# A change to a kernel

A Trainium2 kernel in raw Bass. Each change is traced through the code before it is run; then its result is given, and at the end why.

## The inputs

The reference program's inputs, by name, type and shape:

~~~text
x: float32 [1250, 1024]
src: int32 [21250]
dst: int32 [21250]
edge_type_8: int32 [21250]
edge_weight: float32 [21250]
L0_gnn_wenc: float32 [500, 1024]
L0_gnn_benc: float32 [500]
L0_gnn_wdec: float32 [1024, 500]
L0_gnn_bdec: float32 [1024]
L0_gnn_conv_weight: float32 [500, 500]
L0_gnn_lin_weight: float32 [500, 500]
L0_ffn_w1: float32 [4, 1024, 512]
L0_ffn_b1: float32 [4, 512]
L0_ffn_w2: float32 [4, 512, 1024]
L0_ffn_b2: float32 [4, 1024]
L0_ffn_wr: float32 [1024, 4]
L0_ffn_br: float32 [4]
L1_gnn_weight: float32 [8, 1024, 1024]
L1_gnn_root: float32 [1024, 1024]
L1_gnn_bias: float32 [1024]
L1_gnn_w_gate: float32 [2048, 1024]
L1_gnn_b_gate: float32 [1024]
L1_ffn_gate_w: float32 [8, 1024]
L1_ffn_gate_b: float32 [8]
L1_ffn_expert_bias: float32 [8]
L1_ffn_w1: float32 [8, 1024, 512]
L1_ffn_b1: float32 [8, 512]
L1_ffn_w2: float32 [8, 512, 1024]
L1_ffn_b2: float32 [8, 1024]
~~~

## The kernel

This version passes the check below. Parts that the changes do not touch are left out, as marked.

~~~python
from contextlib import ExitStack
import concourse.bass as bass
import numpy as np
from concourse import mybir
F32 = mybir.dt.float32
F32R = mybir.dt.float32r
BF16 = mybir.dt.bfloat16
I32 = mybir.dt.int32
U32 = mybir.dt.uint32
ALU = mybir.AluOpType
ACT = mybir.ActivationFunctionType
AX = mybir.AxisListType
P = 128
N_NODES = 1250
D = 1024
NT = -(-N_NODES // P)
NPAD = NT * P
LAST = N_NODES - (NT - 1) * P
KD = D // P
HALF = 512
EMB = 500
EMBP = 512
EMBC = EMBP - 8
KE = EMBP // P
N_EDGES = 21250
ET = -(-N_EDGES // P)
RING = 8
RING0 = 16
BATCH = 4
SCATTERED = 47
PAIRS = (N_EDGES + NT * (2 * P - 1)) // (2 * P)
SLOTS = 2 * PAIRS
RING1 = 5
CHANGE, END = 4, 8
def slot_steps(m):
    return (5, 7) if m == 0 else (0, 2, 4, 5, 7) if m % 3 == 0 else (1, 3, 5, 7)
SLOT_AT = [sum(len(slot_steps(i)) for i in range(m)) for m in range(NT + 1)]
UNIT_SLOTS = SLOT_AT[NT] + CHANGE
assert SLOTS % RING == 0 and 4 * UNIT_SLOTS + END - CHANGE == SLOTS
REL = 8
E0 = 4
HID = 512
KH = HID // P
E1 = 8
TSLOTS = -(-((N_NODES + E1 * (P - 1)) // P) // 2) * 2
EPS = 1e-5
RELBITS = 3
ROWSHIFT = 14
NOWHERE = float((1 << 20) + P - 1)
TOKG = [(0, 512), (512, 512), (1024, 256)]
MOEG = [(7, 3), (0, 4), (4, 3)]
MOE_POS = [0, 3, 7]
SUMROW = LAST
PERMUTED = ET - SCATTERED
LIN_AT = [8 + 16 * m for m in range(NT)]
UNIT_ENC, UNIT_CONVLIN, UNIT_DEC = 0, 1, 2
SPLIT_Y = 2 * E0 * len(MOEG)
SPLIT_ROOT = SPLIT_Y + 2 * REL
SPLIT_GATE = SPLIT_ROOT + 2
SPLIT_TOP = SPLIT_GATE + 2
T_LN1 = 0
T_AGG = T_LN1 + 2 * NT
T_LN2 = T_AGG + NT
T_LN3 = T_LN2 + 2 * NT
T_U = T_LN3 + 2 * NT
T_LN4 = T_U + 2 * NT
T_SLOT = T_LN4 + 2 * NT
A_ENC = 0
A_H2 = A_ENC + KE * len(TOKG)
A_LIN = A_H2 + NT
A_UP = A_LIN + NT
A_Y = A_UP + E0 * KH * len(MOEG)
V_PRE = 0
V_DEC = 1
V_ROUTE = V_DEC + 2 * NT
V_DOWN = V_ROUTE + len(TOKG) + 1
V_ROOT = V_DOWN + E0 * 2 * NT
V_GATE0 = V_ROOT + 2 * NT
V_GATE = V_GATE0 + 2 * NT
# ... lines 80 to 82 left out
V_SLOT = V_LIST2 + 1
O_Y = NT
O_MOE = O_Y + 2 * NT * REL
RAW_Y = 16 * 3 * E0 * len(MOEG)
FREE_Y = 13 * E0 * len(MOEG)
def halved(s):
    return s % 6 != 5
def halved_before(s):
    return s - s // 6
def build(nc, a, out):
    ctx = ExitStack()
    with ctx:
        def sb(name, shape, dt=F32):
            return ctx.enter_context(nc.sbuf_tensor(name, shape, dt))
        def sem(name):
            return ctx.enter_context(nc.semaphore(name))
        def dram(name, shape):
            return nc.dram_tensor(name, shape, F32, kind="Internal").ap()
# ... lines 101 to 115 left out
        def place(name, region, shape, dt=F32, skip=0):
            return nc.alloc_sbuf_tensor_at(name, shape, dt, offset=at[region] + 4 * skip)
        X = place("X", "x", [P, NT, D])
        XT = place("XT", "xt", [P, KD, NPAD])
        U = place("U", "u", [P, NT * D])
        W = place("W", "w", [P, 2, 8 * HALF])
        room = place("room", "room", [P, 4, D])
        rows_h2 = XT[:].rearrange("p k n -> p (k n)")[:, 0:RING0 * EMBP].rearrange("p (b n) -> p b n", n=EMBP)
        XN = place("XN", "xn", [P, 2, D])
        OS = place("OS", "os", [P, 4, HALF])
# ... lines 126 to 155 left out
        def scratch(n):
            used[0] += n
            assert used[0] <= KE * NPAD
            return lane[:, used[0] - n:used[0]]
# ... lines 160 to 179 left out
        ident = sb("ident", [P, P])
        before = sb("before", [P, P])
# ... lines 182 to 236 left out
        slot_exp = sb("slot_exp", [P, TSLOTS], I32)
        slot_new = sb("slot_new", [P, TSLOTS], I32)
        slot_tmp = sb("slot_tmp", [P, TSLOTS])
        b_dec = place("b_dec", "os", [P, D])[:]
# ... lines 241 to 245 left out
        tok_perm_val = place("tok_perm_val", "u", [P, NT, TSLOTS], F32R, skip=4 * D)
        tok_in_slot = U[:, 4 * D + HID:4 * D + HID + NT * TSLOTS].rearrange("p (t s) -> p t s", t=NT)
        slot_past = U[:, 5 * D:5 * D + TSLOTS * (E1 - 1)].rearrange("p (s g) -> p s g", g=E1 - 1)
        tok_rows = [place(f"tok_rows{i}", r, [P, D], skip=n) for i, (r, n) in enumerate((("u", 0), ("u", D), ("b2", 0), ("hot", 0)))]
        tok_xh = place("tok_xh", "u", [P, KD, P], F32R, skip=2 * D)
        tok_xl = place("tok_xl", "u", [P, KD, P], F32R, skip=3 * D)
        tok_h = U[:, 4 * D:4 * D + HID]
        tok_hh = [place(f"tok_hh{b}", "u", [P, KH, P], F32R, skip=n * D) for b, n in enumerate((5, 9))]
        tok_hl = [place(f"tok_hl{b}", "u", [P, KH, P], F32R, skip=n * D + HID) for b, n in enumerate((5, 9))]
        tok_b1 = U[:, 6 * D:7 * D].rearrange("p (b n) -> p b n", b=2)
        tok_b2 = U[:, 7 * D:9 * D].rearrange("p (b n) -> p b n", b=2)
        tok_w1h, tok_w1l = (place(f"tok_w1{x}", "xt", [P, KD, HID], F32R, skip=i * 8 * HALF) for i, x in enumerate("hl"))
        tok_w2h, tok_w2l = (place(f"tok_w2{x}", "w", [P, 2 * KH, HALF], F32R, skip=i * 8 * HALF) for i, x in enumerate("hl"))
        tok_raw1 = [place("tok_raw1_0", "room", [P, KD, HID]), place("tok_raw1_1", "x", [P, KD, HID])]
        tok_raw2 = [[place(f"tok_raw2_0{h}", "x", [P, KH, HALF], skip=(8 + 4 * h) * HALF) for h in range(2)],
                    [place("tok_raw2_10", "xt", [P, KH, HALF], skip=16 * HALF), place("tok_raw2_11", "xn", [P, KH, HALF])]]
# ... lines 262 to 264 left out
        pairs = [ctx.enter_context(nc.psum_tensor(f"pair{i}", [P, D], F32)) for i in range(4)]
        banks = [pairs[i // 2][:, (i % 2) * HALF:(i % 2 + 1) * HALF] for i in range(8)]
        a_bank, v_bank, t_bank = banks[0:2], banks[2:4], banks[4:6]
        sum_bank = [banks[2], banks[3], banks[6], banks[7]]
        list_bank = banks[6]
        sum_pair = [pairs[0], pairs[2], pairs[3]]
        perm_iota = banks[7][:, 0:SLOTS]
        sum_iota = banks[4][:, 0:P]
        up_bank, down_bank, tx_bank, th_bank = banks[0:2], banks[2:4], banks[4:6], banks[6]
        def sems(n, *names):
            return [[sem(f"{x}{i}") for i in range(n)] for x in names]
# ... lines 276 to 334 left out
        def rows_of(m):
            return P if m < NT - 1 else LAST
        def os_uses(k, n):
            return (n - k + 3) // 4
        @block.sync
        def _(sp):
# ... lines 341 to 343 left out
            for i in range(2):
                lo, hi = (0, 4) if i == 0 else (4, NT - 1)
                sp.dma_start(X[:, lo:hi, :], tiles[:, lo:hi, :]).then_inc(x_in[i], 16)
            sp.wait_ge(pad_zero, 1)
            sp.dma_start(X[0:LAST, NT - 1, :], a["x"][(NT - 1) * P:N_NODES, :]).then_inc(x_in[2], 16)
            def unit(u):
                return W[:, u % 2, :].rearrange("p (k n) -> p k n", k=8), w_in[u % 2]
            def wide(ap):
                return ap.rearrange("(k p) n -> p k n", p=P)
            w0, s0 = unit(UNIT_ENC)
            sp.dma_start(w0, wide(a["encT"])).then_inc(s0, 16)
            w1, s1 = unit(UNIT_CONVLIN)
            sp.dma_start(w1, wide(a["convlin"])).then_inc(s1, 16)
            for dst, src in (
                (b_enc[:], a["b_enc"]), (b_up[:], a["b_up"]), (b2_rows[:], a["L0_ffn_b2"]),
# ... lines 359 to 375 left out
            with sp.Fori(0, E0) as e:
                for g in range(len(MOEG)):
                    i = len(MOEG) * e + g
                    sp.wait_ge(wl_ready, 16 * i + 1)
                    src = a["L0_ffn_w1"][bass.ds(e, 1), :, :].rearrange("e (k p) n -> p (e k) n", p=P)
                    sp.dma_start(raw[:], src).then_inc(raw_in, 16)
                    sp.wait_ge(wl_ready, 16 * i + 9)
                    for h in range(2):
                        src = a["L0_ffn_w2"][bass.ds(e, 1), :, h * HALF:(h + 1) * HALF].rearrange("e (k p) n -> p (e k) n", p=P)
                        sp.dma_start(raw[:, h * KH:(h + 1) * KH, :], src).then_inc(raw_in, 16)
            def relation(r, h):
                src = a["L1_gnn_weight"][bass.ds(r, 1), :, h * HALF:(h + 1) * HALF]
                sp.dma_start(raw[:], src.rearrange("r (k p) n -> p (r k) n", p=P)).then_inc(raw_in, 16)
            sp.wait_ge(wl_ready, 8 * SPLIT_Y + 1)
# ... lines 390 to 406 left out
            def next_unit(j, src):
                sp.wait_ge(w_free, FREE_Y + 7 * (2 * REL + j) - 3)
                sp.dma_start(unit_raw[:, 0:4, :], wide(src[0:4 * P, :])).then_inc(unit_in[0], 16)
                sp.wait_ge(v_full, V_ROOT + j * NT)
                sp.dma_start(unit_raw[:, 4:8, :], wide(src[4 * P:8 * P, :])).then_inc(unit_in[1], 16)
            def gate0_out_tile(n):
                h, m = divmod(n, NT)
                sp.wait_ge(v_read, V_GATE0 + n + 1)
                sp.dma_start(gate0_dram[m * P:(m + 1) * P, h * HALF:(h + 1) * HALF], OS[:, n % 2, :]).then_inc(gate0_out[n % 2], 16)
# ... lines 416 to 431 left out
            def store_x4(m):
                sp.dma_start(x3_dram[m * P:(m + 1) * P, :], X[:, m, :]).then_inc(x4_stored, 16)
# ... lines 434 to 443 left out
            def weights(new, loads, arrived):
                sp.sem_inc(sp_turn, 1)
                with sp.If(new != 0):
                    for dst, src in loads:
                        sp.dma_start(dst, src).then_inc(arrived, 16)
                with sp.Else():
                    sp.sem_inc(arrived, 16 * len(loads))
            def slot_words(s):
                at = slice(s, s + 1) if isinstance(s, int) else bass.ds(s, 1)
                return (sp.value_load(slot_exp[0:1, at], min_val=0, max_val=E1 - 1),
                        sp.value_load(slot_new[0:1, at], min_val=0, max_val=1))
            def load_w1(e, new, b):
                weights(new, [(tok_raw1[b][:], a["L1_ffn_w1"][bass.ds(e, 1), :, :].rearrange("e (k p) n -> p (e k) n", p=P))], tok_w1_in[b])
            def load_w2(e, new, b):
                weights(new, [(tok_raw2[b][h][:], a["L1_ffn_w2"][bass.ds(e, 1), :, h * HALF:(h + 1) * HALF].rearrange("e (k p) n -> p (e k) n", p=P))
                              for h in range(2)], tok_w2_in[b])
            def load_b1(e, b):
                sp.dma_start(tok_b1[:, b, :], a["L1_ffn_b1"][bass.ds(e, 1), :].rearrange("e n -> (e n)").partition_broadcast(P)).then_inc(tok_b1_in[b], 16)
            def load_b2(e, b):
                sp.dma_start(tok_b2[:, b, :], a["L1_ffn_b2"][bass.ds(e, 1), :].rearrange("e n -> (e n)").partition_broadcast(P)).then_inc(tok_b2_in[b], 16)
            sp.wait_ge(mixed_ready, NT)
            sp.dma_start(tok_raw1[0][:], a["L1_ffn_w1"][0].rearrange("(k p) n -> p k n", p=P)).then_inc(tok_w1_in[0], 16)
# ... lines 466 to 491 left out
        def _(pool):
# ... lines 493 to 502 left out
            pool.wait_ge(iota_done, 3)
            pool.memset(ident[:], 0.0).then_inc(iota_done, 1)
            pool.wait_ge(iota_done, 4)
            pool.affine_select(out=ident[:], in_=ident[:], compare_op=ALU.not_equal, fill=1.0, base=0,
                               pattern=[[-1, P]], channel_multiplier=1).then_inc(iota_done, 1)
            pool.memset(room[:], 0.0).then_inc(room_zero, 1)
            pool.wait_ge(list_zero, 16)
            pool.wait_ge(scatter_ready, 1)
            for n, t in enumerate(range(ET - SCATTERED, ET)):
                if n:
                    pool.wait_ge(perm_done, n * (PERMUTED - 8) // SCATTERED)
                pool.indirect_dma_start(list_dram, bass.IndirectOffsetOnAxis(ap=e_at[:, t:t + 1], axis=0),
                                        e_rec[:, t, :], None).then_inc(scattered, 16)
            pool.wait_ge(list_ready, 1)
            for k in range(4):
                pool.wait_ge(os_out[k], 16 * os_uses(k, NT))
            for s in range(SLOTS):
                if s >= RING0:
                    pool.wait_ge(slot_summed, s + 1)
                pool.indirect_dma_start(rows_h2[:, s % RING0, :], None, h2_dram,
                                        bass.IndirectOffsetOnAxis(ap=l_src[:, s:s + 1], axis=0)
                                        ).then_inc(rows_in[s % RING0], 16)
            pool.wait_ge(inv_stored, 16)
            pool.wait_ge(a_full, A_Y + 1)
            inv_rows = inv_dram.rearrange("n (r o) -> (n r) o", o=1)
            with pool.Fori(0, SLOTS // RING) as i:
                pool.tensor_copy(at_ring[:, 0, :], l_inv_at[:, bass.ds(RING * i, RING)]).then_inc(at_ready, 1)
                pool.wait_ge(at_ready, i + 1)
                pool.sem_inc(issued, 1)
                for k in range(RING):
                    pool.indirect_dma_start(inv_ring[:, k:k + 1], None, inv_rows,
                                            bass.IndirectOffsetOnAxis(ap=at_ring[:, 0, k:k + 1], axis=0)
                                            ).then_inc(inv_in, 16)
                pool.wait_ge(inv_in, 16 * RING * (i + 1))
                pool.sem_inc(issued, 1)
                pool.tensor_copy(l_inv[:, bass.ds(RING * i, RING)], inv_ring[:, :]).then_inc(inv_kept, 1)
                pool.wait_ge(inv_kept, i + 1)
                pool.sem_inc(issued, 1)
# ... lines 541 to 551 left out
            for s in range(SLOTS):
                if s >= RING1:
                    pool.wait_ge(slot_summed, RING0 + SLOTS + s - RING1 + 1)
                pool.indirect_dma_start(rows_y[s % RING1][:], None, y_rows,
                                        bass.IndirectOffsetOnAxis(ap=l_row8[:, s:s + 1], axis=0)
                                        ).then_inc(y_in[s % RING1], 16)
            pool.wait_ge(tok_list_ready, 1)
            pool.wait_ge(xn_stored, 16 * NT)
            pool.wait_ge(x4_stored, 16 * NT)
            def gather(dst, table, s, arrived):
                pool.indirect_dma_start(dst, None, table, bass.IndirectOffsetOnAxis(ap=tok_list[:, s:s + 1], axis=0)
                                        ).then_inc(arrived, 16)
            def scatter(s):
                pool.wait_ge(tok_out_ready, 2 * s + 4)
                pool.indirect_dma_start(out, bass.IndirectOffsetOnAxis(ap=tok_put[:, s:s + 1], axis=0), tok_out[s % 2][:], None,
                                        bounds_check=N_NODES - 1, oob_is_err=False).then_inc(out_done[s % 2], 16)
            for s in range(4):
# ... lines 569 to 588 left out
        def _(pe):
            mm = nc.tensor.matmul
            pe.sem_inc(slot_summed, RING0)
            def unit(u, wide=8):
                return W[:, u % 2, :].rearrange("p (k n) -> p k n", k=wide)
            def uses(u):
                return u // 2 + 1
            def transpose4(n, blocks):
                pe.wait_ge(t_read, n - 1) if not isinstance(n, int) or n >= 2 else None
                for j, blk in enumerate(blocks):
                    last = nc.tensor.transpose(t_bank[t_slot(n)][:, j * P:(j + 1) * P], blk, ident[:])
                return last.then_inc(t_full, 1)
            def t_slot(n):
                return n % 2
            def transpose_x(base):
                for m in range(NT):
                    pe.wait_ge(xn_ready, (base_ln[base]) * NT + m + 1)
                    row = last_rows[m] if base == T_LN4 else XN[:, m % 2, :]
                    for j in range(2):
                        transpose4(base + 2 * m + j, [row[:, (4 * j + q) * P:(4 * j + q + 1) * P] for q in range(4)])
# ... lines 609 to 614 left out
            def permute(t, k, first=False, final=False):
                pe.wait_ge(perm_ready, t + 1)
                mm(list_bank[:, 0:2 * SLOTS], perm_lane[:, k, :], perm_val[:, k, :],
                   start=first, stop=final).then_inc(perm_done, 1)
            column = iter(range(PERMUTED))
            def next_column():
                t = next(column, None)
                if t is not None:
                    permute(t, t % 4, first=(t == 0), final=(t == PERMUTED - 1))
# ... lines 624 to 642 left out
            def from_h(base, k0, tiles=range(NT), between=lambda: None):
                for m in tiles:
                    q = base + m
                    pe.wait_ge(a_read, q - 1)
                    for k in range(KE):
                        last = mm(a_bank[q % 2][:], hT[:, k, m * P:(m + 1) * P], w[:, k0 + k, :],
                                  start=(k == 0), stop=(k == KE - 1))
                        if k == KE - 1:
                            last.then_inc(a_full, 1)
                        between()
# ... lines 653 to 678 left out
            def route(q, products, n, rows):
                for g, (lo, cnt) in enumerate(TOKG):
                    pe.wait_ge(v_read, q + g - 1)
                    for k in range(KD):
                        for i, (weights, xT) in enumerate(products):
                            last = mm(v_bank[(q + g) % 2][0:n, 0:cnt], weights[:, k, :], xT[:, k, lo:lo + cnt],
                                      start=(k + i == 0), stop=(k == KD - 1 and i == len(products) - 1))
                    last.then_inc(v_full, 1)
                pe.wait_ge(v_read, q + len(TOKG))
                for m in range(NT):
                    last = nc.tensor.transpose(v_bank[(q + len(TOKG)) % 2][:, m * 8:m * 8 + n], rows[0:n, m * P:(m + 1) * P], ident[0:n, 0:n])
                last.then_inc(v_full, 1)
            transpose_x(T_LN2)
# ... lines 692 to 694 left out
            def expert(e, sum_constants=False):
                for g, (m0, tiles) in enumerate(MOEG):
# ... lines 697 to 711 left out
                    for m in range(tiles):
                        rows = slice(m * P, (m + 1) * P)
                        for h in range(2):
# ... lines 715 to 717 left out
                            for k in range(KH):
                                piece = h * KH + k
                                if m == 0:
                                    pe.wait_ge(wl_ready, 16 * i + (8 + piece + 2))
                                    if h == 0:
                                        pe.wait_ge(hidden_ready, KH * i + (k + 1))
                                mm(o, hh[:, k, rows], wh[:, piece, :], start=(k == 0), stop=False)
                                mm(o, hl[:, k, rows], wh[:, piece, :], start=False, stop=False)
                                last = mm(o, hh[:, k, rows], wl[:, piece, :], start=False, stop=(k == KH - 1))
                                if m == tiles - 1 and k < KH - 1:
                                    last.then_inc(w_free, 1)
# ... lines 729 to 758 left out
            def sum_slot(s):
# ... lines 760 to 764 left out
                if halved(s):
# ... lines 766 to 771 left out
                    for h in range(2):
                        cols = slice(h * HALF, (h + 1) * HALF)
                        done = mm(o[:, cols], hot_s, low[:, cols], start=False, stop=last)
                else:
                    pe.wait_ge(hot_inv_ready, s // 6 + 1)
                    pe.wait_ge(y_in[s % RING1], 16 * (s // RING1 + 1))
# ... lines 778 to 782 left out
            for j in range(4):
                for m in range(NT):
# ... lines 785 to 787 left out
                    for k in range(KD):
# ... lines 789 to 797 left out
                        if k in slot_steps(m):
                            sum_slot(UNIT_SLOTS * j + SLOT_AT[m] + slot_steps(m).index(k))
                for s in range(CHANGE if j < 3 else END):
                    sum_slot(UNIT_SLOTS * j + SLOT_AT[NT] + s)
            pe.wait_ge(agg_ready, 2)
            def transpose_u(m):
                for j in range(2):
                    transpose4(T_U + 2 * m + j, [u_rows[:, m, (4 * j + q) * P:(4 * j + q + 1) * P] for q in range(4)])
# ... lines 806 to 813 left out
                    for k in range(KD):
                        if m == 0:
                            pe.wait_ge(gate_l_ready, 8 * h + k + 1)
                        o = v_bank[q % 2]
                        mm(o, uh[:, m % 2, k, :], gate_h[h][:, k, :], start=(k == 0), stop=False)
                        mm(o, ul[:, m % 2, k, :], gate_h[h][:, k, :], start=False, stop=False)
                        last = mm(o, uh[:, m % 2, k, :], gate_l[h][:, k, :], start=False, stop=(k == KD - 1))
                    last.then_inc(v_full, 1)
            pe.wait_ge(consts_in, 16 * 8)
            for m in range(NT + 1):
                if m < NT:
                    pe.wait_ge(xn_ready, 3 * NT + m + 1)
                    for j in range(2):
                        transpose4(T_LN4 + 2 * m + j, [last_rows[m][:, (4 * j + q) * P:(4 * j + q + 1) * P] for q in range(4)])
                for g, (lo, cnt) in enumerate(TOKG):
                    if (lo + cnt) // P == m:
                        pe.wait_ge(t_read, T_LN4 + 2 * m)
                        pe.wait_ge(v_read, V_ROUTE2 + g - 1)
                        for k in range(KD):
                            last = mm(v_bank[(V_ROUTE2 + g) % 2][0:E1, 0:cnt], w_route2[:, k, :], XT[:, k, lo:lo + cnt],
                                      start=(k == 0), stop=(k == KD - 1))
                        last.then_inc(v_full, 1)
            pe.wait_ge(v_read, V_ROUTE2 + len(TOKG))
            for m in range(NT):
                last = nc.tensor.transpose(v_bank[(V_ROUTE2 + len(TOKG)) % 2][:, m * 8:m * 8 + E1], score_rows2[0:E1, m * P:(m + 1) * P], ident[0:E1, 0:E1])
            last.then_inc(v_full, 1)
            pe.wait_ge(counts_ready, 2)
            pe.wait_ge(v_read, V_PRE2 - 1)
            b = v_bank[V_PRE2 % 2]
            mm(b[:, 0:E1], before[:], pre[:, 1, 0:E1], start=True, stop=True)
            mm(b[:, 16:16 + E1], ones[:], pre[:, 1, 0:E1], start=True, stop=True).then_inc(v_full, 1)
            pe.wait_ge(tok_perm_ready, 1)
            pe.wait_ge(v_read, V_LIST2 - 1)
            for t in range(NT):
                last = mm(v_bank[V_LIST2 % 2][:, 0:TSLOTS], tok_perm_lane[:, t, :], tok_perm_val[:, t, :],
                          start=(t == 0), stop=(t == NT - 1))
            last.then_inc(v_full, 1)
            def transpose_rows(s):
                pe.wait_ge(tok_rows_in[s % 4], 16 * (s // 4 + 1))
                for j in range(2):
                    for q in range(4):
                        last = nc.tensor.transpose(tx_bank[j][:, q * P:(q + 1) * P], tok_rows[s % 4][:, (4 * j + q) * P:(4 * j + q + 1) * P], ident[:])
                    last.then_inc(tx_full, 1)
            def up(s, b):
                pe.wait_ge(tx_read, 2 * s + 2)
                o = up_bank[b]
                for k in range(KD):
                    pe.wait_ge(tok_w1l_ready, 8 * s + (k + 2))
                    mm(o, tok_xh[:, k, :], tok_w1h[:, k, :], start=(k == 0), stop=False)
                    mm(o, tok_xl[:, k, :], tok_w1h[:, k, :], start=False, stop=False)
                    last = mm(o, tok_xh[:, k, :], tok_w1l[:, k, :], start=False, stop=(k == KD - 1))
                last.then_inc(up_full, 1)
            def transpose_h(s, first=False):
                pe.wait_ge(tok_h_ready, s + 1)
                if not first:
                    pe.wait_ge(tok_hl_ready, s)
                for q in range(KH):
                    last = nc.tensor.transpose(th_bank[:, q * P:(q + 1) * P], tok_h[:, q * P:(q + 1) * P], ident[:])
                last.then_inc(th_full, 1)
            def down(s, b):
                pe.wait_ge(tok_hl_ready, s + 1)
                for h in range(2):
                    pe.wait_ge(tok_out_ready, 2 * s + h + 1)
                    o = down_bank[h]
                    for k in range(KH):
                        piece = h * KH + k
                        pe.wait_ge(tok_w2l_ready, 8 * s + (piece + 2))
                        mm(o, tok_hh[b][:, k, :], tok_w2h[:, piece, :], start=(k == 0), stop=False)
                        mm(o, tok_hl[b][:, k, :], tok_w2h[:, piece, :], start=False, stop=False)
                        last = mm(o, tok_hh[b][:, k, :], tok_w2l[:, piece, :], start=False, stop=(k == KH - 1))
                    last.then_inc(down_full, 1)
            pe.wait_ge(t_read, T_SLOT)
            pe.wait_ge(tok_list_ready, 1)
            transpose_rows(0)
            for s in range(TSLOTS):
                up(s, s % 2)
                if s + 1 < TSLOTS:
                    transpose_rows(s + 1)
                transpose_h(s, first=(s == 0))
                if s > 0:
                    down(s - 1, (s - 1) % 2)
            down(TSLOTS - 1, (TSLOTS - 1) % 2)
        @block.scalar
        def _(act):
            def copy(dst, src, func=ACT.Copy, **kw):
                return nc.scalar.activation(dst, src, func, **kw)
            def take_xT(base):
                for m in range(NT):
                    for j in range(2):
                        n = base + 2 * m + j
                        act.wait_ge(t_full, n + 1)
                        copy(XT[:, 4 * j:4 * j + 4, m * P:(m + 1) * P],
                             t_bank[n % 2][:].rearrange("p (q n) -> p q n", q=4)).then_inc(t_read, 1)
            def roots(n):
                act.wait_ge(stats_ready, n)
                nc.scalar.activation(std[:], mv[:, :, 1], ACT.Sqrt, bias=eps[:]).then_inc(std_ready, 1)
            roots(1)
            take_xT(T_LN1)
            act.wait_ge(consts_in, 16 * 8)
            for g, (lo, n) in enumerate(TOKG):
                for c in range(KE):
                    q = A_ENC + g * KE + c
                    act.wait_ge(a_full, q + 1)
                    nc.scalar.activation(hT[:, c, lo:lo + n], a_bank[q % 2][:, 0:n], ACT.Sigmoid,
                                         bias=b_enc[:, c:c + 1]).then_inc(a_read, 1)
            for m in range(NT):
                q, k = A_H2 + m, m % 4
                act.wait_ge(a_full, q + 1)
                if m >= 4:
                    act.wait_ge(os_out[k], 16 * (m // 4))
                copy(OS[:, k, :], a_bank[q % 2][:]).then_inc(a_read, 1)
                act.wait_ge(a_read, q + 1)
                act.dma_start(h2_dram[m * P:(m + 1) * P, :], OS[:, k, :]).then_inc(os_out[k], 16)
            for s in range(SLOTS):
                if s % BATCH == 0:
                    act.wait_ge(hot1_ready, s // BATCH + 1)
                copy(hot[:, s % RING, :], hot1[:, s % RING, :], scale=l_w[:, s:s + 1]).then_inc(hot_ready, 1)
            act.wait_ge(inv_ready, 1)
            act.dma_start(inv_dram.rearrange("(m p) r -> p m r", p=P), count[:]).then_inc(inv_stored, 16)
# ... lines 933 to 936 left out
            def take_high(base):
                for n in range(base, base + 2 * NT):
                    m, j = divmod(n - base, 2)
                    act.wait_ge(t_full, n + 1)
                    copy(xh[:, 4 * j:4 * j + 4, m * P:(m + 1) * P],
                         t_bank[n % 2][:].rearrange("p (q n) -> p q n", q=4)).then_inc(xh_ready, 1)
            def piece_h(k):
                copy(wh[:, k, :], raw[:, k, :]).then_inc(wh_ready, 1)
# ... lines 945 to 953 left out
            with act.Fori(0, E0) as e:
                for g, (m0, tiles) in enumerate(MOEG):
                    i = len(MOEG) * e + g
                    for c in range(KH):
# ... lines 958 to 964 left out
                        nc.scalar.activation(h_raw[:, c, 0:tiles * P], a_bank[(A_UP + c) % 2][:, 0:tiles * P], ACT.Gelu,
                                             bias=b_up[:, bass.ds(KH * e + c, 1)]).then_inc(a_read, 1)
                    piece_h(KD - 1)
                    act.wait_ge(raw_in, 48 * i + 64)
                    for k in range(KD):
                        h, k4 = divmod(k, KH)
                        if k4 < KH - 1:
                            act.wait_ge(w_free, 13 * i + (7 + h * (KH - 1) + k4 + 1))
                        else:
                            act.wait_ge(v_full, 2 * NT * e + (V_DOWN + 2 * (MOE_POS[g] + tiles - 1) + h + 1))
                        piece_h(k)
            roots(3)
            take_high(T_LN3)
            def split_h(u, full, group):
                act.wait_ge(raw_in, 16 * u + (RAW_Y + 16))
                for k in range(KD):
                    if k < KD - 1:
                        act.wait_ge(w_free, 7 * u + (FREE_Y - 7 + k + 1))
                    else:
                        act.wait_ge(full, group)
                    piece_h(k)
            with act.Fori(0, REL) as r:
                for h in range(2):
                    for m in range(NT):
# ... lines 989 to 996 left out
                        act.wait_ge(a_read, 2 * NT * r + (A_Y + j + 1))
                        act.dma_start(y_dram[m * P:(m + 1) * P, bass.ds(r, 1), h * HALF:(h + 1) * HALF],
                                      OS[:, k:k + 1, :]).then_inc(os_out[k], 16)
            act.wait_ge(inv_listed, 1)
# ... lines 1001 to 1031 left out
            for m in range(NT):
                act.wait_ge(xn_ready, 3 * NT + m + 1)
                act.dma_start(xn_dram[m * P:(m + 1) * P, :], last_rows[m]).then_inc(xn_stored, 16)
                for j in range(2):
                    n = T_LN4 + 2 * m + j
                    act.wait_ge(t_full, n + 1)
                    copy(XT[:, 4 * j:4 * j + 4, m * P:(m + 1) * P],
                         t_bank[n % 2][:].rearrange("p (q n) -> p q n", q=4)).then_inc(t_read, 1)
            new_regs = [act.alloc_register(f"act_new{k}") for k in range(2)]
            def new_experts(s):
                at = slice(s, s + 2) if isinstance(s, int) else bass.ds(s, 2)
                act.reg_load(new_regs, slot_new[0:1, at])
                return [act.snap(r, min_val=0, max_val=1) for r in new_regs]
            def rows_high(s):
                for j in range(2):
                    act.wait_ge(tx_full, 2 * s + (j + 1))
                    copy(tok_xh[:, 4 * j:4 * j + 4, :], tx_bank[j][:].rearrange("p (q n) -> p q n", q=4)).then_inc(tok_xh_ready, 1)
            def hidden_high(s, b):
                act.wait_ge(th_full, s + 1)
                copy(tok_hh[b][:, :, :], th_bank[:].rearrange("p (q n) -> p q n", q=4), ACT.Relu).then_inc(tok_hh_ready, 1)
            def w1_high(b):
                for k in range(KD):
                    copy(tok_w1h[:, k, :], tok_raw1[b][:, k, :]).then_inc(tok_w1h_ready, 1)
            def w2_high(b):
                for k in range(2 * KH):
                    copy(tok_w2h[:, k, :], tok_raw2[b][k // KH][:, k % KH, :]).then_inc(tok_w2h_ready, 1)
            def if_new(new, work, b, ready):
                act.sem_inc(act_turn, 1)
                with act.If(new != 0):
                    work(b)
                with act.Else():
                    act.sem_inc(ready, 8)
# ... lines 1064 to 1076 left out
            with act.Fori(0, TSLOTS // 2 - 1) as i:
                for b in (1, 0):
# ... lines 1079 to 1082 left out
                    if_new(next_new, w1_high, 1 - b, tok_w1h_ready)
                    act.wait_ge(tok_w2_in[b], 32 * i + (32 if b else 64))
                    act.wait_ge(down_full, 4 * i + 2 * (2 - b))
                    if_new(new, w2_high, b, tok_w2h_ready)
            last_s = TSLOTS - 1
            act.reg_load(new_regs[0:1], slot_new[0:1, last_s:last_s + 1])
            new = act.snap(new_regs[0], min_val=0, max_val=1)
            hidden_high(last_s, 1)
            act.wait_ge(tok_w2_in[1], 32 * (TSLOTS // 2))
# ... lines 1092 to 1094 left out
        def _(dve):
            v = nc.vector
            steps = [0]
            def link(ins):
                steps[0] += 1
                ins.then_inc(dve_step, 1)
                dve.wait_ge(dve_step, steps[0])
            def ln_stats(m):
                for h in range(2):
                    last = v.bn_stats(stats[:, m % 2, h, :], X[:, m, h * HALF:(h + 1) * HALF])
                link(last)
                return v.bn_aggr(mv[:, m, :], stats[:, m % 2, :, :].rearrange("p a b -> p (a b)"))
            def second_part(low, high, n, ready):
                dve.wait_ge(*ready)
                v.tensor_tensor(low, t_bank[n % 2][:].rearrange("p (q n) -> p q n", q=4), high.bitcast(F32),
                                ALU.subtract).then_inc(t_read, 1)
            def x_low(m, base):
                for j in range(2):
                    part = (slice(None), slice(4 * j, 4 * j + 4), slice(m * P, (m + 1) * P))
                    second_part(xl[part], xh[part], base + 2 * m + j, (xh_ready, base + 2 * m + j - T_LN2 + 1))
            def normalise(n, base, kept=False, split=False):
                dve.wait_ge(std_ready, n)
                link(v.reciprocal(rstd[:], std[:]))
                for m in range(NT):
                    if m >= 2 and not kept:
                        dve.wait_ge(t_full, base + 2 * m - 2)
                    row = last_rows[m] if kept else XN[:, m % 2, :]
                    v.tensor_scalar(row, X[:, m, :], mv[:, m, 0:1], rstd[:, m:m + 1],
                                    ALU.subtract, ALU.mult).then_inc(xn_ready, 1)
# ... lines 1124 to 1127 left out
            def keep_scores(q, n, rows):
                for g, (lo, cnt) in enumerate(TOKG):
                    dve.wait_ge(v_full, q + g + 1)
                    v.tensor_copy(rows[0:n, lo:lo + cnt], v_bank[(q + g) % 2][0:n, 0:cnt]).then_inc(v_read, 1)
# ... lines 1132 to 1161 left out
            def slot_groups(out_i, tmp, n, groups):
                link(v.tensor_scalar(tmp, iota_free[:, 0:n], pre[:, 5, 0:1], None, ALU.is_ge))
                for g in range(1, groups):
                    link(v.scalar_tensor_tensor(tmp, iota_free[:, 0:n], pre[:, 5, g:g + 1], tmp, ALU.is_ge, ALU.add))
                link(v.tensor_scalar(out_i, tmp, float(groups - 1), None, ALU.min))
# ... lines 1167 to 1182 left out
            def first_ln():
                for m in range(NT):
                    if m in (0, 4, NT - 1):
                        dve.wait_ge(x_in[(0, 4, NT - 1).index(m)], 16)
                    last = ln_stats(m)
                last.then_inc(stats_ready, 1)
                normalise(1, T_LN1)
# ... lines 1190 to 1206 left out
            def permute(t, k, first=False):
                if not first:
                    dve.wait_ge(perm_done, t - 3)
                col = (lambda ap: ap[:, t:t + 1]) if isinstance(t, int) else (lambda ap: ap[:, bass.ds(t, 1)])
                v.tensor_scalar(perm_lane[:, k, :], perm_iota[:, 0:P], col(e_lane), None, ALU.is_equal)
                v.tensor_scalar(perm_val[:, k, 0:SLOTS], perm_iota, col(e_slot), col(e_pack), ALU.is_equal, ALU.mult)
                v.tensor_scalar(perm_val[:, k, SLOTS:2 * SLOTS], perm_iota, col(e_slot), col(e_w), ALU.is_equal,
                                ALU.mult).then_inc(perm_ready, 1)
# ... lines 1215 to 1230 left out
            def make_hots(lo):
                col = lambda ap: ap[:, lo:lo + BATCH]
                ks = slice(lo % RING, lo % RING + BATCH)
                def wide(ap, n):
                    return ap.unsqueeze(2).broadcast_to([P, BATCH, n])
                def iota(n):
                    return sum_iota[:, 0:n].unsqueeze(1).broadcast_to([P, BATCH, n])
                v.tensor_tensor(hotr[:, ks, :], iota(REL), wide(col(l_rel), REL), ALU.is_equal)
                v.tensor_tensor(hot1[:, ks, :], iota(P), wide(col(l_row), P), ALU.is_equal).then_inc(hot1_ready, 1)
            tile_regs = [dve.alloc_register(f"tile{k}") for k in range(BATCH)]
            def add_slots(lo):
                regs = [tile_regs[s % BATCH] for s in range(lo, lo + BATCH)]
                dve.reg_load(regs, l_tile[0:1, lo:lo + BATCH])
                tiles = [dve.snap(r, min_val=0, max_val=NT - 1) for r in regs]
                for s, t in zip(range(lo, lo + BATCH), tiles):
                    dve.wait_ge(slot_summed, RING0 + s + 1)
                    if s > 0:
                        dve.wait_ge(slot_added, s)
                    v.tensor_tensor(agg[:, bass.ds(t, 1), :], sum_bank[s % 4][:].rearrange("p (o n) -> p o n", o=1),
                                    agg[:, bass.ds(t, 1), :], ALU.add).then_inc(slot_added, 1)
            dve.wait_ge(t_read, T_LN1 + 2 * NT)
            link(v.tensor_copy(sum_iota, iota_free[:, 0:P]))
# ... lines 1253 to 1316 left out
            def piece_l(unit, k):
                dve.wait_ge(wh_ready, 8 * unit + (k + 1))
                v.tensor_tensor(wl[:, k, :], raw[:, k, :], wh[:, k, :].bitcast(F32), ALU.subtract).then_inc(wl_ready, 1)
            for k in range(KD):
                piece_l(0, k)
            def expert(e, final=False):
                def column(ap, at):
                    return ap[:, at:at + 1] if final else ap[:, bass.ds(at, 1)]
                def finish(m):
                    for h in range(2):
                        cols = slice(h * HALF, (h + 1) * HALF)
                        last = v.tensor_tensor(X[:, m, cols], X[:, m, cols], pairs[3][:, cols], ALU.add)
                    link(last)
                    return ln_stats(m)
# ... lines 1331 to 1377 left out
            def split_l(u):
                for k in range(KD):
                    piece_l(u, k)
            with dve.Fori(0, REL) as r:
                for h in range(2):
                    split_l(2 * r + (SPLIT_Y + h + 1))
            pair_regs = [dve.alloc_register(f"pair_tile{k}") for k in range(BATCH)]
            def pair_tiles(lo):
                dve.reg_load(pair_regs, l_tile[0:1, lo:lo + BATCH])
                return [dve.snap(r, min_val=0, max_val=NT - 1) for r in pair_regs[0::2]]
            def serve(s):
                if s % BATCH == 0:
# ... lines 1390 to 1395 left out
                if halved(s):
                    n = halved_before(s)
                    dve.wait_ge(high_ready, n + 1)
                    v.scalar_tensor_tensor(low_y[s % RING1][:], rows_y[s % RING1][:], l_inv[:, s:s + 1],
                                           high_y[n % 3][:].bitcast(F32), ALU.mult, ALU.subtract).then_inc(low_ready, 1)
                else:
                    if s >= 6:
                        dve.wait_ge(slot_summed, RING0 + SLOTS + s - 5)
                    v.tensor_scalar(hot_inv[:], iota_free[:, 0:P], l_row[:, s:s + 1], l_inv[:, s:s + 1],
                                    ALU.is_equal, ALU.mult).then_inc(hot_inv_ready, 1)
            def add_pair(p, tile, evicted):
                dve.wait_ge(slot_summed, RING0 + SLOTS + 2 * p + 2)
                dve.wait_ge(slot_added, SLOTS + p)
                dve.wait_ge(v_read, V_ROOT + evicted)
                v.tensor_tensor(u_rows[:, bass.ds(tile, 1), :], sum_pair[p % 3][:].rearrange("p (o n) -> p o n", o=1),
                                u_rows[:, bass.ds(tile, 1), :], ALU.add).then_inc(slot_added, 1)
            def evict(q, added):
                j, m = divmod(q, NT)
# ... lines 1414 to 1416 left out
                if j < 2:
                    dve.wait_ge(slot_added, SLOTS + added)
                    v.tensor_tensor(u_rows[:, m, cols], o[:], u_rows[:, m, cols], ALU.add).then_inc(v_read, 1)
                else:
                    n = q - 2 * NT
                    if n >= 2:
                        dve.wait_ge(gate0_out[n % 2], 16 * (n // 2))
                    v.tensor_tensor(OS[:, n % 2, :], o[:], b_gate[:, cols], ALU.add).then_inc(v_read, 1)
            AHEAD = 3
            tiles = {}
            def step(s, evicted):
                if s % BATCH == 2:
                    tiles[0], tiles[1] = pair_tiles(s - 2)
                if s % 2 == 0 and s > 0:
                    add_pair((s - 2) // 2, tiles[((s - 2) // 2) % 2], min(evicted, 2 * NT))
                if s + AHEAD < SLOTS:
                    serve(s + AHEAD)
# ... lines 1434 to 1440 left out
            for j in range(4):
                for m in range(NT):
                    for i in range(len(slot_steps(m))):
                        s = UNIT_SLOTS * j + SLOT_AT[m] + i
                        step(s, j * NT + m - (i < 1 and m > 0))
                        if i == 0 and m > 0:
                            evict(j * NT + m - 1, s // 2)
                for i in range(CHANGE if j < 3 else END):
                    s = UNIT_SLOTS * j + SLOT_AT[NT] + i
                    step(s, (j + 1) * NT - (i < 1))
# ... lines 1451 to 1459 left out
            def gate_low(k):
                dve.wait_ge(gate_h_ready, k + 1)
                h, k8 = divmod(k, KD)
                v.tensor_tensor(gate_l[h][:, k8, :], gate_raw[h][:, k8, :], gate_h[h][:, k8, :].bitcast(F32), ALU.subtract).then_inc(gate_l_ready, 1)
            def u_low(m):
                for j in range(2):
                    part = (slice(None), m % 2, slice(4 * j, 4 * j + 4), slice(None))
                    second_part(ul[part], uh[part], T_U + 2 * m + j, (uh_ready, 2 * m + j + 1))
# ... lines 1468 to 1494 left out
            def first_w1_low(pieces):
                for k in pieces:
                    dve.wait_ge(tok_w1h_ready, k + 1)
                    v.tensor_tensor(tok_w1l[:, k, :], tok_raw1[0][:, k, :], tok_w1h[:, k, :].bitcast(F32),
                                    ALU.subtract).then_inc(tok_w1l_ready, 1)
# ... lines 1500 to 1523 left out
            link(v.tensor_copy(slot_exp[:], slot_tmp[:]))
            v.memset(slot_new[:, 0:1], 1)
            link(v.tensor_tensor(slot_new[:, 1:TSLOTS], slot_exp[:, 1:TSLOTS], slot_exp[:, 0:TSLOTS - 1], ALU.not_equal))
            v.sem_inc(slot_exp_ready, 1)
            v.sem_inc(tok_out_ready, 2)
# ... lines 1529 to 1547 left out
            v.sem_inc(tok_list_ready, 1)
            dve_news = [dve.alloc_register(f"dve_new{k}") for k in range(2)]
            def new_experts(s):
                at = slice(s, s + 2) if isinstance(s, int) else bass.ds(s, 2)
                dve.reg_load(dve_news, slot_new[0:1, at])
                return [dve.snap(r, min_val=0, max_val=1) for r in dve_news]
            def rows_low(s):
                for j in range(2):
                    part = (slice(None), slice(4 * j, 4 * j + 4), slice(None))
                    dve.wait_ge(tok_xh_ready, 2 * s + (j + 1))
                    v.tensor_tensor(tok_xl[part], tx_bank[j][:].rearrange("p (q n) -> p q n", q=4), tok_xh[part].bitcast(F32),
                                    ALU.subtract).then_inc(tx_read, 1)
            def hidden_rows(s, i, b):
                dve.wait_ge(tok_b1_in[b], 16 * i + 16)
                dve.wait_ge(up_full, s + 1)
                v.tensor_tensor(tok_h[:], up_bank[b][:], tok_b1[:, b, 0:HID], ALU.add).then_inc(tok_h_ready, 1)
            def hidden_low(s, b):
                dve.wait_ge(tok_hh_ready, s + 1)
                v.scalar_tensor_tensor(tok_hl[b][:, :, :], th_bank[:].rearrange("p (q n) -> p q n", q=4), 0.0,
                                       tok_hh[b][:, :, :].bitcast(F32), ALU.max, ALU.subtract).then_inc(tok_hl_ready, 1)
            def w1_low(s, b):
                for k in range(KD):
                    dve.wait_ge(tok_w1h_ready, 8 * s + (k + 1))
                    v.tensor_tensor(tok_w1l[:, k, :], tok_raw1[b][:, k, :], tok_w1h[:, k, :].bitcast(F32),
                                    ALU.subtract).then_inc(tok_w1l_ready, 1)
            def w2_low(s, b):
                for k in range(2 * KH):
                    dve.wait_ge(tok_w2h_ready, 8 * s + (k + 1))
                    v.tensor_tensor(tok_w2l[:, k, :], tok_raw2[b][k // KH][:, k % KH, :], tok_w2h[:, k, :].bitcast(F32),
                                    ALU.subtract).then_inc(tok_w2l_ready, 1)
            def if_new(new, work, s, b, ready):
                dve.sem_inc(dve_turn, 1)
                with dve.If(new != 0):
                    work(s, b)
                with dve.Else():
                    dve.sem_inc(ready, 8)
            def out_rows(s, b):
                dve.wait_ge(tok_xb_ready, s + 1)
                dve.wait_ge(tok_out_free, s + 1)
                for h in range(2):
                    cols = slice(h * HALF, (h + 1) * HALF)
                    dve.wait_ge(down_full, 2 * s + (h + 1))
                    v.tensor_tensor(tok_out[b][:, cols], down_bank[h][:], tok_x[b][:, cols], ALU.add).then_inc(tok_out_ready, 1)
# ... lines 1591 to 1615 left out
def kernel(**inputs):
# ... lines 1617 to 1619 left out
    def padded(a, shape, fill=0):
        return np.pad(a, [(0, n - m) for n, m in zip(shape, a.shape)], constant_values=fill)
# ... lines 1622 to 1635 left out
    aps = {k: nc.dram_tensor(f"in_{k}", v.shape, mybir.dt.from_np(v.dtype), kind="ExternalInput").ap() for k, v in arrays.items()}
    out = nc.dram_tensor("out", (N_NODES, D), F32, kind="ExternalOutput").ap()
# ... lines 1638 to 1641 left out
~~~

## The check

Each version is built for the chip and then run in the instruction-level simulator with its race detector on. The run must end, and the outputs must be finite and agree with the reference within bounds. A version can fail by a data race, a semaphore race, a deadlock, NaN or inf, wrong values, a read of memory that it has not written, or a refusal by the build. The simulator fills memory that was never written with NaN and refuses most reads of bytes that still belong to an earlier tile.

## Change 1, to the kernel above

~~~diff
--- before.py
+++ after.py
@@ -856,12 +856,17 @@
                     last.then_inc(tx_full, 1)
             def up(s, b):
                 pe.wait_ge(tx_read, 2 * s + 2)
+                (breg,) = pe_regs
+                pe.reg_load([breg], slot_new[0:1, 0:1])
+                r = pe.snap(breg, min_val=0, max_val=1)
+                w1 = W[:].rearrange("p b (k n) -> p (b k) n", n=HID)
                 o = up_bank[b]
                 for k in range(KD):
                     pe.wait_ge(tok_w1l_ready, 8 * s + (k + 2))
                     mm(o, tok_xh[:, k, :], tok_w1h[:, k, :], start=(k == 0), stop=False)
                     mm(o, tok_xl[:, k, :], tok_w1h[:, k, :], start=False, stop=False)
                     last = mm(o, tok_xh[:, k, :], tok_w1l[:, k, :], start=False, stop=(k == KD - 1))
+                    mm(banks[7], ident[:], W[:, bass.ds(r, 1), k * HID:(k + 1) * HID].rearrange("p o n -> p (o n)"), start=(k == 0), stop=(k == KD - 1))
                 last.then_inc(up_full, 1)
             def transpose_h(s, first=False):
                 pe.wait_ge(tok_h_ready, s + 1)
@@ -884,6 +889,7 @@
                     last.then_inc(down_full, 1)
             pe.wait_ge(t_read, T_SLOT)
             pe.wait_ge(tok_list_ready, 1)
+            pe_regs = [pe.alloc_register("pe_new")]
             transpose_rows(0)
             for s in range(TSLOTS):
                 up(s, s % 2)
~~~

### Trace

1. The diff, in order.
   - `up`: adds `pe.reg_load([breg], slot_new[0:1, 0:1])` and a snap bounded to 0..1. It also adds `w1`, a view of `W`, which nothing uses.
   - `up`, inside the k loop: adds a matmul with stationary `ident`, moving `W[:, bass.ds(r, 1), k*HID:(k+1)*HID]` and output `banks[7]`. It carries no increment and no wait.
   - Before the slot loop: adds `pe_regs`, one register named `pe_new`.

2. Value of r. DVE runs `v.memset(slot_new[:, 0:1], 1)`. The following `link`ed write covers columns 1 to TSLOTS-1 only, so column 0 keeps 1. DVE then increments `tok_list_ready`, and PE waits for 1 before any `up`. The load is therefore ordered after the memset, and r = 1 on every trip. The bound 0..1 matches the two halves of `W`.

3. Shapes. `W` is [128, 2, 4096] fp32, and the slice is [128, 1, 512], flattened to [128, 512]. With k = 7 the columns are 3584..4095, inside the half. `ident` is [128, 128] fp32, so both operands are fp32 in SBUF. The output is 512 fp32, exactly one bank. `w1` merges b and k with steps 4096 = 8*512, so the view is regular.

4. Does `banks[7]` collide with anything? In the slot loop `up_bank` is banks 0 and 1, `down_bank` 2 and 3, `tx_bank` 4 and 5, and `th_bank` 6. The group starts at k = 0 and stops at k = 7, alone in its bank. The start flag clears bits of that bank only, so the interleaved groups in `up_bank` survive. Older users were `perm_iota`, `sum_bank[3]` and `pairs[3]`. The DVE reads printed for them precede `tok_list_ready` in its program. No printed line puts another engine on bank 7 during the slots.

5. Who owns the bytes of `W[:, 1, :]` in this phase? `tok_w2h, tok_w2l` are placed in region "w" with skip `i * 8 * HALF`, i.e. 0 and 4096 words. `W` sits at the same offset, and half 1 is words 4096..8191. So `W[:, 1, k*512:(k+1)*512]` is exactly `tok_w2l[:, k, :]`. DVE writes it in `w2_low`: `v.tensor_tensor(tok_w2l[:, k, :], ...)` with `.then_inc(tok_w2l_ready, 1)`.

6. Is the new read ordered with those writes? `up(s)` waits on `tx_read`, `2*s+2`, and on `tok_w1l_ready`, `8*s + (k+2)`. Neither is `tok_w2l_ready`, which on PE only `down` waits for.
   - PE order is up(0), rows(1), h(0), up(1), rows(2), h(1), down(0), up(2), and so on. `up(s+1)` precedes `down(s)`.
   - Slot s's second weights are gated on ACT by `down_full`, `4*i + 2*(2-b)`. Taking i = 0, b = 1, the slot is s = 1 and the value is 2, so down(0) is done. ACT then runs `w2_high` for slot 1 and DVE follows with `w2_low(1, 1)`.
   - After down(0), PE goes straight to `up(2)`. It reads half 1 while DVE may be writing it for slot 1.

7. Could `tok_w1l_ready` order them by chance? For `up(2)` the waits are 18 to 25, met by `w1_low` for slot 2. ACT does `if_new(next_new, w1_high, 1 - b, ...)` before the `down_full` wait and before `w2_high`. The DVE loop body is left out. If it keeps ACT's order, `w1_low(2)` comes before `w2_low(1)`, and the waits of `up(2)` are met before those writes begin. The reverse DVE order would close this gap where slot 2 is new, but no printed line shows it.

8. Middle trip, s = 8: the writes for slot 8 start after down(7), and PE's next work is `up(9)`; the same overlap occurs. TSLOTS = 18, so the last overlap is slot 16's writes against `up(17)`. Writes happen only when `slot_new` is nonzero. With 8 experts over 18 slots, changes after slot 0 are expected. Slot 0 is always new, and `up(1)` also has no wait on `tok_w2l_ready`.

9. Does the write see the read finished in the other direction? Slot s's writes follow down(s-1), hence follow `up(s)`. Only `up(s+1)` is exposed. The engines run independently, so nothing else orders them.

10. Weighing. The result in bank 7 is never read, so values stay right, and earlier contents of `W` are finite. Register, shape and bank close. What remains is PE reading `tok_w2l` bytes against DVE's `w2_low`, with only the unseen DVE order able to close it. The forecast is a data race on `W[:, 1, :]`.

Verdict before the run: it fails with a data race (chance of passing: 6 in 100).

### Result

The version read memory that it had not written, or went out of bounds.

~~~text
RuntimeError: Attempt to read data for sbuf tensor W_52 (id: 10) accessed memory that's potentially conflicting with
  - tok_w2l_117 (line 117, 
~~~

## Trying a fix

The message says that a read through `W` met bytes that conflict with `tok_w2l`; the rest, with any further tensors, is cut off. Step 5 has the overlap: `tok_w2l` lies at word 4096 of region "w", which is `W[:, 1, :]`, and r = 1. The added matmul in `up` set this off. It names the older tensor `W` for bytes that now belong to `tok_w2l`, so a wait alone would not cure it. The place is wrong too: `up` waits for nothing of `tok_w2l_ready`. A repair has to read through `tok_w2l`, after its pieces are written and before they are rewritten. `down` offers both: it waits for each piece, and its `down_full` gates the next `w2_high`. A new `tok_w2l_ready` wait in `up(s + 1)` could deadlock if DVE waits for `up_full` first.

~~~diff
--- before.py
+++ after.py
@@ -857,8 +857,4 @@
             def up(s, b):
                 pe.wait_ge(tx_read, 2 * s + 2)
-                (breg,) = pe_regs
-                pe.reg_load([breg], slot_new[0:1, 0:1])
-                r = pe.snap(breg, min_val=0, max_val=1)
-                w1 = W[:].rearrange("p b (k n) -> p (b k) n", n=HID)
                 o = up_bank[b]
                 for k in range(KD):
@@ -867,5 +863,4 @@
                     mm(o, tok_xl[:, k, :], tok_w1h[:, k, :], start=False, stop=False)
                     last = mm(o, tok_xh[:, k, :], tok_w1l[:, k, :], start=False, stop=(k == KD - 1))
-                    mm(banks[7], ident[:], W[:, bass.ds(r, 1), k * HID:(k + 1) * HID].rearrange("p o n -> p (o n)"), start=(k == 0), stop=(k == KD - 1))
                 last.then_inc(up_full, 1)
             def transpose_h(s, first=False):
@@ -877,4 +872,8 @@
                 last.then_inc(th_full, 1)
             def down(s, b):
+                (breg,) = pe_regs
+                pe.reg_load([breg], slot_new[0:1, 0:1])
+                r = pe.snap(breg, min_val=0, max_val=1)
+                w2 = tok_w2l[:].bitcast(F32)
                 pe.wait_ge(tok_hl_ready, s + 1)
                 for h in range(2):
@@ -886,4 +885,6 @@
                         mm(o, tok_hh[b][:, k, :], tok_w2h[:, piece, :], start=(k == 0), stop=False)
                         mm(o, tok_hl[b][:, k, :], tok_w2h[:, piece, :], start=False, stop=False)
+                        if h == 1:
+                            mm(banks[7], ident[:], w2[:, bass.ds(KH * r + k, 1), :].rearrange("p o n -> p (o n)"), start=(k == 0), stop=(k == KH - 1))
                         last = mm(o, tok_hh[b][:, k, :], tok_w2l[:, piece, :], start=False, stop=(k == KH - 1))
                     last.then_inc(down_full, 1)
~~~

At h = 1 the wait covers piece KH + k, and every lower piece, so either value of r picks a written piece of `tok_w2l`. The read precedes the matmul that raises `down_full`, so the next slot's writes follow it. Bank 7 holds its own group of four matmuls, and its result stays unused. The new risks are the register expression on a bitcast view and a left-out user of bank 7. Both look small beside the forms already printed. Chance of passing: 84 in 100.

The patched version passed the check.

The run confirms that the read is accepted under the name `tok_w2l` in `down`; the patched version was not run on a chip. The patch cures the fault and adds no wait. It changes the name and the place of the read together, so the pass alone does not separate the two; the message is what points to the name. The try also rests on left-out lines: the increment that `tok_w2l_ready` needs before the first piece, since piece 0 of slot 0 waits for 2, and the gate on the last slot's `w2_high` are not printed. It gives up part of the change: the matmul leaves `up`, four pieces a slot replace eight, and `r` now chooses between column halves of `tok_w2l`, not halves of `W`. Dropping the unused `w1` was not tested alone.

## Why change 1 failed

The deciding rule is the check's: most reads of bytes that still belong to another tile are refused, whatever the order, and this matmul's read is one of them. Before the change, the printed slot-phase matmuls that read region "w" named `tok_w2h` and `tok_w2l`, behind `tok_w2l_ready`. `down(0)` precedes `up(2)` and its last wait asks for 9, so all eight pieces of slot 0 are written by then, on every schedule, provided that the left-out lines raise `tok_w2l_ready` by one before the first piece. An earlier `up` may trip first.

On a chip (not run) the read would, from `up(2)` on, return words of `tok_w2l`, or words in the middle of a rewrite. They go to `banks[7]`, which no printed slot-phase line reads, so only the checker objects.

The trace in hindsight. Step 5 found the deciding fact, "is exactly `tok_w2l[:, k, :]`", but steps 6 to 9 asked only whether reads and writes were ordered. None asked under which name the bytes were last written. Step 10 then said that shape and bank close and "What remains is" the race. That assumed a read through the older alias `W` is acceptable once ordered.

Step 7 itself left the race open to an unseen DVE order. A fault certain on every schedule should have ranked above it.

Step 8's "the same overlap occurs" also states more than step 7 allows, since the overlap depends on that order and on `slot_new`. Step 9's "Slot s's writes follow down(s-1)" does not cover slot 0, which has no earlier `down`; no printed wait puts `up(0)` before `w2_low` of slot 0. Its "nothing else orders them" again claims more than step 7 allows, since a left-out DVE order could do so.

The race of step 6, if real, is absent from the patched version: its read comes after the waits on `tok_w2l_ready` and before the matmul that raises `down_full`.

To carry over. When a change reads a buffer through an older overlapping placement, check which name last wrote those bytes before asking about ordering. Most reads that are fully ordered behind the other name's writes are still refused by this checker.
